# A change to a kernel

A Trainium2 kernel in Tile. Each change is traced through the code before it is run; then its result is given, and at the end why.

## The inputs

From the reference program:

~~~python
kernel_name = 'mk_gps_d1_gnn_r8_a1f707'
~~~

The reference program's inputs, by name, type and shape:

~~~text
x: float32 [1250, 512]
src: int32 [40000]
dst: int32 [40000]
edge_attr_20: float32 [40000, 20]
edge_attr_3: float32 [40000, 3]
edge_weight: float32 [40000]
L0_gnn_W_in2f_s: float32 [128, 128]
L0_gnn_W_in2f_v: float32 [128, 128]
L0_gnn_Wf1: float32 [20, 128]
L0_gnn_bf1: float32 [128]
L0_gnn_Wf2: float32 [128, 768]
L0_gnn_bf2: float32 [768]
L0_gnn_W1_s: float32 [256, 128]
L0_gnn_W1_v: float32 [256, 128]
L0_gnn_W2_s: float32 [128, 128]
L0_gnn_W2_v: float32 [128, 128]
L0_mix_Wq: float32 [512, 512]
L0_mix_bq: float32 [512]
L0_mix_Wk: float32 [512, 512]
L0_mix_bk: float32 [512]
L0_mix_Wv: float32 [512, 512]
L0_mix_bv: float32 [512]
L0_mix_Wo: float32 [512, 512]
L0_mix_bo: float32 [512]
L0_mix_gamma: float32 [512]
L0_mix_beta: float32 [512]
L0_ffn_router_w: float32 [8, 512]
L0_ffn_w_gate: float32 [8, 512, 1024]
L0_ffn_w_up: float32 [8, 512, 1024]
L0_ffn_w_down: float32 [8, 1024, 512]
~~~

## The kernel

This version passes the check below. Parts that the changes do not touch are left out, as marked.

~~~python
import math
from contextlib import ExitStack
import concourse.bass as bass
import concourse.tile as tile
from concourse import mybir
from concourse.masks import make_identity
from concourse.ap import dram_disjoint_views
from concourse._compat import with_exitstack
F32 = mybir.dt.float32
F32R = mybir.dt.float32r
BF16 = mybir.dt.bfloat16
F16 = mybir.dt.float16
I32 = mybir.dt.int32
AF = mybir.ActivationFunctionType
OP = mybir.AluOpType
AX = mybir.AxisListType
PSUM = bass.MemoryType.PSUM
DRAM = bass.MemoryType.DRAM
P = 128
N = 1250
D = 512
C = 128
E = 40000
NT = (N + P - 1) // P
NCH = (E + P - 1) // P
GC = 4
GL = 8
LE = GL * P
NG = (E + LE - 1) // LE
WN = 42
R1 = N + P
OV = 6 * P
RO = 3 * R1
RS = 39 * P
MW = 8 * 128 + 16
RBF = 20
NH = 8
NE = 8
HID = 1024
NB = 3
SB = NT
NS = NE * SB
LN_EPS = 1e-5
LOG2 = math.log(2.0)
# ... lines 45 to 50 stand in the diff
@with_exitstack
def gps_layer(ctx: ExitStack, tc: tile.TileContext, a, out):
    nc = tc.nc
    V, S, T, G = nc.vector, nc.scalar, nc.tensor, nc.gpsimd
    consts = ctx.enter_context(tc.tile_pool(name="consts", bufs=1))
    dram = ctx.enter_context(tc.tile_pool(name="dram", bufs=1, space=DRAM))
    def row_bcast(pool, name, width):
        t = pool.tile([P, width], F32, name=name + "_b")
        nc.sync.dma_start(t, bass.AP(tensor=a[name].tensor, offset=a[name].offset,
# ... lines 60 to 63 left out
    ident = consts.tile([P, P], F32, name="ident")
    make_identity(nc, ident)
    jp = consts.tile([P, P], I32, name="jp")
    G.iota(jp, pattern=[[1, P]], base=0, channel_multiplier=-1)
    lower = consts.tile([P, P], F32, name="lower")
    V.tensor_scalar(lower, jp, 0.0, None, op0=OP.is_lt)
    trash_i = consts.tile([P, 1], I32, name="trash_i")
    G.iota(trash_i, pattern=[[0, 1]], base=N, channel_multiplier=1)
# ... lines 72 to 74 left out
    V.tensor_scalar(place, trash, -float(N), None, op0=OP.add)
# ... lines 76 to 78 left out
    V.tensor_scalar(trash1, trash, 1.0, None, op0=OP.add)
    num_i = consts.tile([P, P], I32, name="num_i")
    G.iota(num_i, pattern=[[1, P]], base=0, channel_multiplier=0)
    num = consts.tile([P, P], F32, name="num")
    V.tensor_copy(num, num_i)
    before = consts.tile([P, P], BF16, name="before")
    V.tensor_scalar(before, jp, 0.0, None, op0=OP.is_gt)
    ones_b = consts.tile([P, P], BF16, name="ones_b")
    V.memset(ones_b, 1.0)
    first_i = consts.tile([P, NE], I32, name="first_i")
    G.iota(first_i, pattern=[[SB * P, NE]], base=0, channel_multiplier=0)
    first_slot = consts.tile([P, NE], F32, name="first_slot")
    V.tensor_copy(first_slot, first_i)
    e_i = consts.tile([P, NE], I32, name="e_i")
    G.iota(e_i, pattern=[[-1, NE]], base=NE, channel_multiplier=0)
    e_rank = consts.tile([P, NE], F32, name="e_rank")
    V.tensor_copy(e_rank, e_i)
    zd = dram.tile([N, D], F32, name="zd")
    table = dram.tile([N, D], F32, name="table")
    tab3 = dram.tile([3, N, D], BF16, name="tab3")
    sums = dram.tile([RS, MW], F32, name="sums")
    sum_views = dram_disjoint_views(sums, 3)
    f_hi = dram.tile([RBF, NCH * P], F32, name="f_hi")
    f_lo = dram.tile([RBF, NCH * P], F32, name="f_lo")
    rel_d = dram.tile([NG, LE], BF16, name="rel_d")
    to_d = dram.tile([P, NCH], F16, name="to_d")
    yb_d = dram.tile([9, NCH * P], BF16, name="yb_d")
    def rsqrt(pool, r, v, width, n=P):
        y = pool.tile([P, width], F32, name="rs_y")
        S.activation(y[:n], v, AF.Ln)
        S.activation(y[:n], y[:n], AF.Exp, scale=-0.5)
        h = pool.tile([P, width], F32, name="rs_h")
        V.tensor_mul(h[:n], y[:n], y[:n])
        V.tensor_mul(h[:n], h[:n], v)
        V.tensor_scalar(h[:n], h[:n], -0.5, 1.5, op0=OP.mult, op1=OP.add)
        V.tensor_mul(r, y[:n], h[:n])
    def norm_stats(pool, src):
# ... lines 116 to 123 left out
        V.tensor_scalar(ve, mv[:, :, 1], LN_EPS, None, op0=OP.add)
# ... lines 125 to 127 left out
    def normed(dst, src, mv, r, t):
        n = rows(t)
        V.tensor_scalar(dst, src, mv[:n, t, 0:1], r[:n, t:t + 1],
                        op0=OP.subtract, op1=OP.mult)
    def softplus_shifted(pool, dst, src, n, w, bias=None, scale=1.0):
        b = 0.0 if bias is None else bias
        u = pool.tile([P, w], F32, name="sp_u")
        S.activation(u[:, :n], src, AF.Abs, bias=b, scale=scale)
        S.activation(u[:, :n], u[:, :n], AF.Exp, scale=-1.0)
        S.activation(u[:, :n], u[:, :n], AF.Ln, bias=one, scale=1.0)
        r = pool.tile([P, w], F32, name="sp_r")
        if bias is None:
            V.tensor_scalar(r[:, :n], src, scale, 0.0, op0=OP.mult, op1=OP.max)
        else:
            V.tensor_scalar(r[:, :n], src, bias, 0.0, op0=OP.add, op1=OP.max)
        return lambda: V.scalar_tensor_tensor(dst, u[:, :n], -LOG2, r[:, :n],
                                              op0=OP.add, op1=OP.add)
    ep = ExitStack()
    epool = ep.enter_context(tc.tile_pool(name="epool", bufs=1))
    ry0 = epool.tile([P, NCH], F32, name="ry0")
    yc = epool.tile([P, NCH, 3], F32, name="yc")
    to_f = epool.tile([P, NCH], F32, name="to_f")
    row_i = epool.tile([P, NCH], I32, name="row_i")
    jb_i = epool.tile([1, NG], I32, name="jb_i")
    bad_i = epool.tile([1, 1], I32, name="bad_i")
    p2s = ExitStack()
    k2 = {}
    def edge_constants():
        p2 = p2s.enter_context(tc.tile_pool(name="p2", bufs=1, side="right"))
        k2['w1r'] = w1r = p2.tile([96, C], F32, name="w1r")
        V.memset(w1r, 0.0)
        yield
        for o in (0, 32, 64):
# ... lines 161 to 166 stand in the diff
        V.tensor_copy(w1s, w1r)
        V.tensor_sub(w1s[64:96], w1r[64:96], w1s[64:96].bitcast(F32))
        k2['stack'] = stack = []
        for k in range(3):
            st = p2.tile([96, LE], F32R, name=f"st{k}")
            V.memset(st.bitcast(F32), 1.0)
            stack.append(st)
# ... lines 174 to 191 left out
        k2['half'] = half = p2.tile([P, 1], F32, name="half")
        V.memset(half, 0.5)
        wn_i = p2.tile([P, 1], I32, name="wn_i")
# ... lines 195 to 209 left out
    p1x, psx, p1wx, mx = (ExitStack() for _ in range(4))
    p1w = p1wx.enter_context(tc.tile_pool(name="p1w", bufs=2, side="right"))
    p1 = p1x.enter_context(tc.tile_pool(name="p1", bufs=1))
    ptw = p1x.enter_context(tc.tile_pool(name="ptw", bufs=2))
    ps1 = psx.enter_context(tc.tile_pool(name="ps1", bufs=3, space=PSUM))
# ... lines 215 to 219 left out
    def advance():
        for j in list(jobs):
            if next(j, j) is j:
                jobs.remove(j)
            fill()
    with ExitStack() as top, ExitStack() as kvx:
# ... lines 226 to 230 left out
        w_in = p1.tile([P, 2, 2, C], F32R, name="w_in")
        wq = [p1w.tile([P, D], F32, name=f"wq{j}", bufs=1) for j in range(4)]
        wk, wv = (p1.tile([P, 2, 4, D], F32R, name=k) for k in ("wk", "wv"))
        kv = p1.tile([P, 4, P], F32, name="kv")
        nil = p1.tile([1, 2 * (P + 2)], F32R, name="nil")
        vts = [p1.tile([P, 4, P + 2], F32, name=f"vt{k}") for k in range(2)]
        pkv = [ps1kv.tile([P, 2, P + 2], F32, name=f"pkv{k}") for k in range(2)]
        bad = p1.tile([P, 2], F32, name="bad")
        ZW = MW // 8
        zero = p1.tile([P, ZW], F32, name="zero")
        def zero_sums(k):
            nc.sync.dma_start(
                sums[k * P:(k + 1) * P, :].rearrange("p (j c) -> p j c", j=8),
                zero[:, None, :].to_broadcast([P, 8, ZW]))
        def start():
            to_i = p1.tile([P, 2, NCH], I32, name="to_i")
            yield
            nc.sync.dma_start(to_i[:, 1], a["to_n"])
            nc.sync.dma_start(to_i[:, 0], a["to_pc"])
            G.memset(zero, 0.0)
            G.memset(kv, 0.0)
            G.memset(ksum, 0.0)
            V.memset(nil.bitcast(F32), 0.0)
            for vt in vts:
                V.memset(vt[:, :, P:], 1.0)
            for k in range(2):
                T.matmul(pkv[k].rearrange("p j c -> p (j c)"), nil[:, :P], nil,
                         start=True, stop=False)
            yield
            yield
            to_h = p1.tile([P, NCH], F16, name="to_h")
            V.tensor_copy(to_h, to_i[:, 1])
            V.tensor_copy(to_f, to_i[:, 0])
            yield
            nc.sync.dma_start(to_d, to_h)
        def product(ps, n, lhs, rhs, b):
            h = slice(64 * (b // 2), 64 * (b // 2) + 64)
            T.matmul(ps[:n], ones_r[h, :n], bias_r[h, b % 2, :], start=True, stop=False)
            k = 0
            for l, r_ in PASSES:
                for j in range(4):
                    k += 1
                    T.matmul(ps[:n], lhs[:, l, j, :n], rhs[:, r_, j, :], start=False, stop=(k == 12))
# ... lines 274 to 278 left out
        def split_weights(parts, eng):
            raws = {}
            todo = [(dst, j, src) for dst, k in parts for j, src in enumerate(blocks(k))]
            for i in range(0, len(todo) + 2, 2):
# ... lines 283 to 287 left out
                for k in (i - 2, i - 1):
                    if 0 <= k < len(todo):
                        dst, j, _ = todo[k]
                        raw = raws.pop(k)
                        S.copy(dst[:, 0, j, :], raw)
                        eng.tensor_sub(dst[:, 1, j, :], raw, dst[:, 0, j, :].bitcast(F32))
        def small_weights():
# ... lines 295 to 299 left out
            G.memset(b_raw, 0.0)
# ... lines 301 to 317 left out
            with tc.tile_pool(name="pf", bufs=2, side="right") as pf:
# ... lines 319 to 350 left out
        def by_feature(t, got):
            n = rows(t)
            zT = p1w.tile([P, 2, 4, P], F32R, name="zT", bufs=4)
            ps = ps1.tile([P, 4, P], F32, name="ps")
# ... lines 355 to 364 left out
        def elu1(dst, ps, n, low=V):
# ... lines 366 to 373 left out
        def node(t):
# ... lines 375 to 391 left out
            pt = ps1.tile([P, 4, C], F32, name="ps")
# ... lines 393 to 402 left out
            S.activation(tb[:n], pt[:n].rearrange("p j c -> p (j c)"), AF.Copy,
                         scale=1.0 / math.sqrt(C))
            yield
            nc.sync.dma_start(table[t * P:t * P + n, :], tb[:n])
            for l in range(3):
                t3 = p1w.tile([P, D], BF16, name="t3", bufs=3)
                S.copy(t3[:n], tb[:n])
                yield
                nc.sync.dma_start(tab3[l, t * P:t * P + n, :], t3[:n])
                if l < 2:
                    G.tensor_sub(tb[:n], tb[:n], t3[:n])
                    yield
        def values_out():
            while len(keyed) < NT:
                yield
            for j in range(4):
                for h in range(2):
                    b = slice(64 * h, 64 * h + 64)
                    (V.tensor_copy, S.copy)[h](kv[b, j, b], pkv[j // 2][b, j % 2, b])
                    (V.tensor_copy, S.copy)[h](ksum[b, j, h:h + 1], pkv[j // 2][b, j % 2, P:P + 1])
            ws = [p1w.tile([P, D], F32, name="w_raw", bufs=4) for _ in range(4)]
# ... lines 424 to 426 left out
            pkt = ps1.tile([P, 4, P], F32, name="ps")
            for j in range(4):
                T.transpose(pkt[:, j, :], kv[:, j, :], ident)
            yield
            kvt = p1.tile([P, 4, P], F32, name="kvt")
            S.copy(kvt, pkt)
            yield
            for j in range(4):
                po = ps1.tile([P, D], F32, name="ps")
                T.matmul(po, kvt[:, j, :], ws[j], start=True, stop=True)
                S.copy(kvo[:, j, :], po)
                yield
            for w, src in zip(wq, blocks("Wq")):
                nc.sync.dma_start(w, src)
            valued.append(True)
        pos = p1.tile([P, 2], F16, name="pos")
        cnt = p1.tile([P, NCH, 4], F32, name="cnt")
        CB = P // 2
        pcs = ps1c.tile([P, 2, CB, 4], F32, name="pcs")
        QC = 10
        ids_of, eqs = {}, {}
        def counted(k):
            for j0, j1, lo, hi in ((0, 2, 0, NCH), (2, 3, 0, NCH - 1), (3, 4, 2, NCH)):
                u0, u1 = max(lo, k * CB), min(hi, (k + 1) * CB)
                S.copy(cnt[:, u0:u1, j0:j1], pcs[:, k % 2, u0 - k * CB:u1 - k * CB, j0:j1])
        def load_ids(q):
            lo, hi = max(q - 1, 0), min(q + QC + 2, NCH)
            ids = ptw.tile([P, (QC + 3) * P], F16, name="ids", bufs=3)
            nc.sync.dma_start(ids[:, :(hi - lo) * P],
                              bass.AP(tensor=to_d.tensor, offset=to_d.offset + lo * P,
                                      ap=[[0, P], [1, (hi - lo) * P]]))
            ids_of[q] = ids
        def compare(d):
            q = d // QC * QC
            lo = max(q - 1, 0)
            a0, a1 = max(d - 1, 0), min(d + 3, NCH)
            eq = ptw.tile([P, 4, P], F16, name="eq", bufs=2 * EQ)
            V.tensor_scalar(eq[:, :a1 - a0, :].rearrange("p c e -> p (c e)"),
                            ids_of[q][:, (a0 - lo) * P:(a1 - lo) * P],
                            to_f[:, d:d + 1], None, op0=OP.is_equal)
            eqs[d] = eq
            if d % QC == QC - 1 and d + 1 + 2 * QC < NCH:
                load_ids(d + 1 + 2 * QC)
        def count(d):
            eq, a0 = eqs.pop(d), max(d - 1, 0)
            for c, k in ((d, 0), (d - 1, 2), (d + 2, 3)):
                if 0 <= c < NCH:
                    w = 2 if k == 0 else 1
                    T.matmul(pcs[:, c // CB % 2, c % CB, k:k + w], eq[:, c - a0, :], pos[:, :w],
                             start=True, stop=True)
            if d % CB == 1 and d > CB:
                counted(d // CB - 1)
        def fill():
            if fills[0] < fills[1]:
                compare(fills[0])
                fills[0] += 1
        def same_targets():
            V.memset(pos, 1.0)
            V.tensor_copy(pos[:, 1:2], place)
            V.memset(cnt[:, :, 2:4], 0.0)
            for k in range(3):
                load_ids(k * QC)
            yield
            yield
            done = 0
            while done < NCH:
                ready_to = max(fills[0] - 1, done)
                while fills[0] < fills[1]:
                    fill()
                if fills[0] == NCH:
                    ready_to = NCH
# ... lines 498 to 506 left out
            while not ready:
                yield
            yield from targets()
        def targets():
            pt_ = top.enter_context(tc.tile_pool(name="pt", bufs=1, side="right"))
            own_i = pt_.tile([P, 2, NCH], I32, name="own_i")
            nc.sync.dma_start(own_i, bass.AP(tensor=a["base"].tensor, offset=a["base"].offset,
                                             ap=[[0, P], [1, 2 * NCH]]))
            two = pt_.tile([P, NCH], F32, name="two")
            V.tensor_scalar(two, cnt[:, :, 1], -0.5, place, op0=OP.mult, op1=OP.add)
# ... lines 517 to 522 left out
            V.scalar_tensor_tensor(near, near, 0.5, two, op0=OP.is_gt, op1=OP.mult)
# ... lines 524 to 526 left out
            V.scalar_tensor_tensor(many, cnt[:, :, 0], 2.5, near, op0=OP.is_gt, op1=OP.add)
            pm = ps1.tile([P, NCH], F32, name="ps")
            T.matmul(pm, before, many, start=True, stop=True)
            pt = ps1.tile([P, NCH], F32, name="ps")
# ... lines 531 to 540 left out
            slot = pt_.tile([P, NCH], F32, name="slot")
# ... lines 542 to 551 left out
            pb = ps1.tile([P, 1], F32, name="ps")
# ... lines 553 to 577 left out
        def directions():
            pd = top.enter_context(tc.tile_pool(name="pd", bufs=1, side="right"))
# ... lines 580 to 620 left out
            pd = top.enter_context(tc.tile_pool(name="pd", bufs=1, side="right"))
# ... lines 622 to 661 left out
        FW = RBF * NCH // FP
        flat = [d.rearrange("k e -> (k e)").rearrange("(p w) -> p w", p=P)
                for d in (a["fT"], f_hi[:, :], f_lo[:, :])]
        def features(pfp):
            fs = {}
            for q in range(FP + 2):
                if q >= 2:
                    cols = slice((q - 2) * FW, (q - 1) * FW)
# ... lines 670 to 672 left out
                    fs[q] = [pfp.tile([P, FW], F32 if k == "fr" else F32R, name=k)
                             for k in ("fr", "fh", "fl")]
                    nc.sync.dma_start(fs[q][0], flat[0][:, q * FW:(q + 1) * FW])
                if 1 <= q <= FP:
                    fr, fh, fl = fs[q - 1]
# ... lines 678 to 706 left out
    w1r, w1s, w2r, w2s, b2r, b2s, half, win_no, sel, stack = (
# ... lines 708 to 710 left out
    with p1wx, p2s, tc.tile_pool(name="ps2", bufs=2, space=PSUM) as ps2:
        p2x = ExitStack()
        p2w = p2x.enter_context(tc.tile_pool(name="p2w", bufs=2))
# ... lines 714 to 716 left out
        def load_group(g):
            lo = g * LE
# ... lines 719 to 725 left out
            yr = p2w.tile([9, LE], BF16, name="yr", bufs=3)
            nc.sync.dma_start(yr[:, :w], yb_d[:, lo:lo + w])
            j = nc.values_load(jb_i[0:1, g:g + 1], engines=[mybir.EngineType.SP],
                               min_val=0, max_val=N - WN,
                               skip_runtime_bounds_check_because="it is clamped to that above")
            t3 = p2w.tile([W3, D], BF16, name="t3", bufs=3)
            tv = p2w.tile([W3, C], F32, name="tv", bufs=3)
            for k in range(3):
                nc.sync.dma_start(t3[k * WN:(k + 1) * WN, :], tab3[k, bass.ds(j, WN), :])
                nc.sync.dma_start(tv[k * WN:(k + 1) * WN, :],
                                  table[bass.ds(j, WN), (k + 1) * C:(k + 2) * C])
            groups[g] = (st, rb, yr, t3, tv)
        def hots_start(g):
            _, rb, _, _, _ = groups[g]
            w = min(LE, NCH * P - g * LE)
            ha = p2w.tile([W3, LE], BF16, name="ha")
            V.tensor_scalar(ha[:, :w], rb[:, :w], win_no[:W3], None, op0=OP.is_equal)
            hb = p2w.tile([W3, LE], F32, name="hb")
            hots[g] = (ha, hb)
        def half_w(hg):
            return min(GC * P, NCH * P - hg * GC * P)
        def hots_y(hg):
            g, o = hg // 2, (hg % 2) * GC * P
            w = half_w(hg)
            ha, hb = hots[g]
            yr = groups[g][2]
            py = ps2.tile([P, GC * P], F32, name="ph", bufs=1)
            T.matmul(py[:W3, :w], sel.rearrange("k i n -> k (i n)"), yr[:, o:o + w],
                     start=True, stop=True)
            pyb[hg] = py
        def hots_b(hg):
            g, o = hg // 2, (hg % 2) * GC * P
            w = half_w(hg)
            ha, hb = hots[g]
            V.tensor_mul(hb[:, o:o + w], ha[:, o:o + w], pyb.pop(hg)[:W3, :w])
        def hidden_units(hg):
            st, o = groups[hg // 2][0], (hg % 2) * GC * P
            w = half_w(hg)
# ... lines 764 to 781 stand in the diff
            hidden[hg] = hs
        def products(c):
            hg, k = divmod(c, GC)
            g = hg // 2
            cols = slice(k * P, (k + 1) * P)
            eo = slice((c % GL) * P, (c % GL + 1) * P)
            pw = ps2.tile([P, 4, C], F32, name="pw")
            hs = hidden[hg]
            pwf = pw.rearrange("p j f -> p (j f)")
            T.matmul(pwf, ones_r[0:64], b2s, start=True, stop=False)
            for x_, y_ in ((1, 0), (0, 1), (0, 0)):
                T.matmul(pwf, hs[:, x_, cols], w2s[:, y_], start=False, stop=(x_ + y_ == 0))
            filt[c] = pw
            pg = ps2.tile([P, 4, C], F32, name="pg")
            _, _, _, t3, tv = groups[g]
# ... lines 797 to 799 left out
        def dots(hg, k):
            c = hg * GC + k
            if c >= NCH:
                return
            if k == 0:
                dotp[hg] = ps2.tile([P, GC, C], F32, name="pd")
            eo = slice((c % GL) * P, (c % GL + 1) * P)
            T.matmul(dotp[hg][:, k, :], hots[hg // 2][1][:, eo], groups[hg // 2][4],
                     start=True, stop=True)
        scaled, whole = {}, {}
        def scale(c):
            w = p2w.tile([P, 4, C], F32, name="w", bufs=3)
            S.activation(w, filt.pop(c), AF.Copy, scale=ry0[:, c:c + 1])
            scaled[c] = w
        def messages(c):
            w, pg, pd = scaled.pop(c), took.pop(c), dotp[c // GC]
            m = p2w.tile([P, 9 * C + 16], F32, name="m", bufs=5)
            mb = m[:, :9 * C].rearrange("p (j f) -> p j f", j=9)
            G.tensor_copy(m[:, 9 * C:], to_f[:, c:c + 1].to_broadcast([P, 16]))
# ... lines 819 to 830 stand in the diff
                out_offset=bass.IndirectOffsetOnAxis(ap=row_i[:, c:c + 1], axis=0),
                in_=m[:, C:], in_offset=None, compute_op=OP.add)
        def attend(t):
            n = rows(t)
            new = lambda: ps2.tile([P, D], F32, name="pa", bufs=1)
            def transposed(parts):
                pt = new()
                for j, part in enumerate(parts):
                    T.transpose(pt[:, j * P:j * P + n], part, ident[:n, :n])
# ... lines 840 to 872 stand in the diff
                T.matmul(pden[:n, 2 * j:2 * j + 2], qT[:, j, :n], ksum[:, j, :],
                         start=True, stop=True)
            yield
            den = p1w.tile([P, NH], F32, name="den")
            V.tensor_scalar(den[:n], pden[:n, :NH], 1e-6, None, op0=OP.max)
            V.reciprocal(den[:n], den[:n])
            q = qf.rearrange("p (h d) -> p h d", h=NH)
# ... lines 880 to 889 stand in the diff
            V.tensor_add(x[:n, t, :], po[:n], x[:n, t, :])
        def attention():
            for t in range(NT):
                yield from attend(t)
        NHG = (NCH + GC - 1) // GC
        load_group(0)
        load_group(1)
        hots_start(0)
        for hg in range(2):
            hots_y(hg)
            hots_b(hg)
        first = [hidden_units(hg) for hg in range(2)]
# ... lines 902 to 917 stand in the diff
                load_group(c // GL + 2)
            if c + 1 < NCH:
# ... lines 920 to 937 stand in the diff
            pass
        mx.close()
        p2x.close()
        pl = p2x.enter_context(tc.tile_pool(name="pl", bufs=2))
        def add_first(o, idc, k, dst):
            px = ps2.tile([P, P], F32, name="ph", bufs=1)
            idb = pl.tile([P, P], F32, name="idb")
            V.tensor_copy(idb, idc.to_broadcast([P, P]))
            T.transpose(px, idb, ident)
            same = pl.tile([P, P], F32, name="same")
            V.tensor_scalar(same, px, idc, None, op0=OP.is_equal)
            scr = pl.tile([P, P], F32, name="scr")
            cn = pl.tile([P, 1], F32, name="cn")
            V.scalar_tensor_tensor(scr, px, idc, lower, op0=OP.is_equal, op1=OP.mult, accum_out=cn)
            off = pl.tile([P, 1], F32, name="off")
            V.tensor_sub(off, trash, idc)
            V.scalar_tensor_tensor(off, cn, 0.5, off, op0=OP.is_gt, op1=OP.mult)
            ri = pl.tile([P, 1], I32, name="ri")
            V.scalar_tensor_tensor(ri, off, float(k * R1), idc, op0=OP.add, op1=OP.add)
            acc = pl.tile([P, MW], F32, name="acc")
            V.memset(acc[:, 8 * C:], 0.0)
            for hf in range(2):
                pa = ps2.tile([P, 4 * C], F32, name="pw")
                T.matmul(pa, same, o[:, hf * 512:(hf + 1) * 512], start=True, stop=True)
                S.copy(acc[:, hf * 512:(hf + 1) * 512], pa)
            G.indirect_dma_start(out=dst[:, :],
                                 out_offset=bass.IndirectOffsetOnAxis(ap=ri[:, 0:1], axis=0),
                                 in_=acc, in_offset=None, compute_op=OP.add)
        with tc.manual_schedule():
            late = []
            for b in range(OV // P):
                o = pl.tile([P, MW], F32, name="o", bufs=OV // P)
                nc.sync.dma_start(o, sums[RO + b * P:RO + (b + 1) * P, :])
                late.append(o)
            for b, o in enumerate(late):
                idc = pl.tile([P, 1], F32, name="idc")
                V.tensor_scalar(idc, o[:, 8 * C:8 * C + 1], float(N - 1), None, op0=OP.min)
                add_first(o[:, :8 * C], idc, b % 3, sum_views[b % 3])
        bad_v = nc.values_load(bad_i[0:1, 0:1], min_val=0, max_val=4 * P)
        with tc.If(bad_v > 0):
            zs = pl.tile([P, MW], F32, name="zs")
# ... lines 979 to 985 stand in the diff
            with tc.For_i(0, NCH, 1) as c:
                nc.sync.dma_start(fr[:RBF, :], a["fT"][:, bass.ds(c * P, P)])
                fi = pl.tile([P, 1], I32, name="fi_s")
                nc.sync.dma_start(fi, a["from_g"].rearrange("g e -> (g e)")[bass.ds(c * P, P)]
                                  .rearrange("(p o) -> p o", o=1))
                yk, rk, tk = (pl.tile([P, w], F32, name=f"{k}_s")
                              for k, w in (("yk", 3), ("rk", 1), ("tk", 1)))
                V.tensor_copy(yk, yc[:, bass.ds(c, 1), :].rearrange("p o i -> p (o i)"))
# ... lines 994 to 1005 stand in the diff
                w = pl.tile([P, 4, C], F32, name="w_s")
                S.activation(w, pw, AF.Copy, scale=rk)
                g = pl.tile([P, 4, C], F32, name="g_s")
                G.indirect_dma_start(out=g.rearrange("p j f -> p (j f)"), out_offset=None,
                                     in_=table[:, :],
                                     in_offset=bass.IndirectOffsetOnAxis(ap=fi[:, 0:1], axis=0))
                m = pl.tile([P, 9, C], F32, name="m_s")
                dot = pl.tile([P, C], F32, name="dot_s")
                V.tensor_mul(m[:, 0:2, :], g[:, 0:1, :].to_broadcast([P, 2, C]), w[:, 0:2, :])
                V.tensor_mul(m[:, 6:9, :], g[:, 1:4, :], w[:, 3:4, :].to_broadcast([P, 3, C]))
                V.tensor_scalar(dot, g[:, 1, :], yk[:, 0:1], None, op0=OP.mult)
                for i in (1, 2):
                    V.scalar_tensor_tensor(dot, g[:, 1 + i, :], yk[:, i:i + 1], dot,
                                           op0=OP.mult, op1=OP.add)
                V.scalar_tensor_tensor(m[:, 2, :], dot, 1.0 / math.sqrt(3.0), w[:, 2, :],
                                       op0=OP.mult, op1=OP.mult)
                for i in range(3):
                    V.tensor_scalar(m[:, 3 + i, :], m[:, 0, :], yk[:, i:i + 1], None, op0=OP.mult)
# ... lines 1024 to 1026 left out
    with tc.tile_pool(name="p3", bufs=1) as p3, \
            tc.tile_pool(name="p3w", bufs=2) as p3w, \
            tc.tile_pool(name="ps3", bufs=8, space=PSUM) as ps3:
# ... lines 1030 to 1055 left out
                pt = ps3.tile([P, 4, P], F32, name="ps")
# ... lines 1057 to 1059 left out
            p1t = ps3.tile([P, 4, P], F32, name="ps")
# ... lines 1061 to 1068 left out
            po = ps3.tile([P, 4, C], F32, name="ps")
# ... lines 1070 to 1075 left out
    with tc.tile_pool(name="p4", bufs=1) as p4, \
            tc.tile_pool(name="p4w", bufs=2) as p4w, \
            tc.tile_pool(name="ps4", bufs=8, space=PSUM) as ps4:
# ... lines 1079 to 1086 left out
        for t in range(NT):
# ... lines 1088 to 1092 left out
            pt = ps4.tile([P, 4, P], F32, name="ps")
# ... lines 1094 to 1097 left out
            pl = ps4.tile([P, NE], F32, name="ps")
# ... lines 1099 to 1105 left out
        G.iota(dmy_i, pattern=[[P, NT]], base=1, channel_multiplier=1)
# ... lines 1107 to 1109 left out
        V.tensor_scalar(valid, tok, float(N), None, op0=OP.is_le)
        oh = p4.tile([P, 2, NT, NE], F32, name="oh")
        def best(l, k):
# ... lines 1113 to 1117 left out
            first = p4.tile([P, NT], F32, name=f"first{k}")
# ... lines 1119 to 1133 left out
        mb = p4.tile([P, NT + 1, NE], BF16, name="mb")
        V.memset(mb, 0.0)
        V.tensor_add(mb[:, :NT], oh[:, 0], oh[:, 1])
        pos = ps4.tile([P, NT + 1, NE], F32, name="ps")
        T.matmul(pos, before, mb, start=True, stop=False)
# ... lines 1139 to 1142 left out
        slots = p4.tile(shape, F32, name="slots")
# ... lines 1144 to 1147 left out
        slot = p4.tile([P, 2, NT], F32, name="slot")
# ... lines 1149 to 1153 left out
        V.tensor_scalar(si, si, 7, None, op0=OP.arith_shift_right)
        row = p4.tile([P, 2, NT], F32, name="row")
# ... lines 1156 to 1160 left out
        with tc.tile_pool(name="p4t", bufs=1) as p4t:
# ... lines 1162 to 1176 left out
            pid = ps4.tile([P, NS], F32, name="ps")
            for i in range(2 * NT):
                T.matmul(pid, at_row[:, i, :], id_blk[:, i, :], start=(i == 0), stop=(i == 2 * NT - 1))
            pwt = ps4.tile([P, NS], F32, name="ps")
# ... lines 1181 to 1185 left out
        ids = p4.tile([P, NS], F32, name="ids")
# ... lines 1187 to 1190 left out
        V.tensor_scalar(off, ids, 0.0, trash1, op0=OP.is_equal, op1=OP.mult)
# ... lines 1192 to 1199 left out
        with tc.tile_pool(name="p5w", bufs=10) as p5w, \
                tc.tile_pool(name="p5r", bufs=3) as p5r, \
                tc.tile_pool(name="p5", bufs=1) as p5, \
                tc.tile_pool(name="p5x", bufs=2) as p5x:
# ... lines 1204 to 1212 left out
            for e in range(NE):
                xT = p5x.tile([P, 2, 4, CAP], F32R, name="xT")
                for b in range(NB):
# ... lines 1216 to 1218 left out
                    pt = ps4.tile([P, 4, P], F32, name="ps")
                    for j in range(4):
                        T.transpose(pt[:, j, :], xg[:, j * P:(j + 1) * P], ident)
                    cols = slice(b * P, (b + 1) * P)
# ... lines 1223 to 1225 left out
                for c in range(4):
# ... lines 1227 to 1229 left out
                    for h in range(2):
                        q = 2 * c + h
                        hs = slice(h * P, (h + 1) * P)
                        pg, pu = (ps4.tile([P, 512], F32, name="ps") for _ in range(2))
# ... lines 1234 to 1247 left out
                for b in range(NB):
                    s = e * SB + b
                    cols = slice(b * P, (b + 1) * P)
                    py = ps4.tile([P, D], F32, name="ps")
# ... lines 1252 to 1270 left out
        with tc.If(most > NB), tc.tile_pool(name="p6", bufs=1) as p6:
            for e in range(NE):
                nb = nc.values_load(nbi[0:1, e:e + 1], min_val=0, max_val=SB)
                with tc.For_i(NB, nb, 1) as b:
# ... lines 1275 to 1284 left out
                    pt = ps4.tile([P, 4, P], F32, name="ps")
                    for j in range(4):
                        T.transpose(pt[:, j, :], xg[:, j * P:(j + 1) * P], ident)
                    xT = p6.tile([P, 4, P], F32, name="xT")
                    S.copy(xT, pt)
                    act = p6.tile([P, 8, P], F32, name="act")
                    for q in range(8):
                        hs = slice(q * P, (q + 1) * P)
                        pg, pu = (ps4.tile([P, P], F32, name="ps") for _ in range(2))
                        for ps, w in ((pg, wg), (pu, wu)):
                            for j in range(4):
                                T.matmul(ps, w[:, j, hs], xT[:, j, :], start=(j == 0), stop=(j == 3))
                        S.activation(act[:, q, :], pg, AF.Silu)
                        V.tensor_mul(act[:, q, :], pu, act[:, q, :])
                    py = ps4.tile([P, D], F32, name="ps")
# ... lines 1300 to 1302 left out
                    V.tensor_scalar(y, py, wt, None, op0=OP.mult)
                    add_rows(y, ai[:, 0:1])
def kernel(**inputs):
    import numpy as np
    import concourse.bacc as bacc
    from concourse.bass_utils import run_bass_kernel_spmd
    i = {k: np.asarray(v) for k, v in inputs.items()}
    def by_chunk(v, fill):
        v = v.reshape(E, -1)
        padded = np.full((NCH * P, v.shape[1]), fill, v.dtype)
        padded[:E] = v
        return np.ascontiguousarray(
            padded.reshape(NCH, P, v.shape[1]).transpose(1, 0, 2)).reshape(P, -1)
    def in_order(v, n, fill):
        v = v.reshape(E, -1)
        padded = np.full((n, v.shape[1]), fill, v.dtype)
        padded[:E] = v
        return padded
    src, dst = i["src"], i["dst"]
    to = np.concatenate([src, np.arange(N + P - (NCH * P - E), N + P, dtype=src.dtype)])
    group, chunk = np.arange(3 * WN), np.arange(NCH)
    arrays = {
        "x": i["x"],
        "from_g": np.pad(dst, (0, NG * LE - E), mode="edge").reshape(NG, LE),
        "to_pc": to.reshape(NCH, P).T,
        "to_n": to.reshape(P, NCH),
        "fT": in_order(i["edge_attr_20"], NCH * P, 0.0).T,
        "r_pc": by_chunk(i["edge_attr_3"], 1.0),
        "r_n": in_order(i["edge_attr_3"], NCH * P, 1.0).reshape(P, -1),
# ... lines 1332 to 1337 stand in the diff
        "Wf2_o": i["L0_gnn_Wf2"][:, :4 * C].reshape(C, 2, C, 2).transpose(0, 1, 3, 2)
                 .reshape(C, 4, C)[:, [2, 0, 1, 3]].reshape(C, 4 * C),
        "bf2_o": i["L0_gnn_bf2"][:4 * C].reshape(2, C, 2).transpose(0, 2, 1)
                 .reshape(4, C)[[2, 0, 1, 3]].reshape(1, 4 * C),
        "rwT": i["L0_ffn_router_w"].T,
# ... lines 1343 to 1349 left out
    arrays = {f"in_{k}": np.ascontiguousarray(v) for k, v in arrays.items()}
# ... lines 1351 to 1358 left out
~~~

## The check

Each version is built for the chip and then run in the instruction-level simulator with its race detector on. The run must end, and the outputs must be finite and agree with the reference within bounds. A version can fail by a data race, a semaphore race, a deadlock, NaN or inf, wrong values, a read of memory that it has not written, or a refusal by the build. The simulator fills memory that was never written with NaN and refuses most reads of bytes that still belong to an earlier tile. Tile gives a tile its slot at its first write; tiles of one tag take their slots in the order in which the code first writes them, while other ready work may be reordered; a deadlock over slots is found when the kernel is built.

## Change 1, to the kernel above

~~~diff
--- before.py
+++ after.py
@@ -45,6 +45,7 @@
 Y0 = 1.0 / math.sqrt(4.0 * math.pi)
 Y1 = math.sqrt(3.0 / (4.0 * math.pi))
 BIG = 1.0e30
+HIGH = 40.0
 NPIECES = [(0, 512), (512, 1024), (1024, N)]
 def rows(t):
     return min(P, N - t * P)
@@ -161,6 +162,7 @@
             nc.sync.dma_start(w1r[o:o + RBF, :], a["Wf1"])
             if o != 32:
                 nc.sync.dma_start(w1r[o + RBF:o + RBF + 1, :], a["bf1"])
+                nc.sync.dma_start(w1r[o + RBF + 1:o + RBF + 2, :], a["shift"])
         yield
         yield
         k2['w1s'] = w1s = p2.tile([96, C], F32R, name="w1s")
@@ -764,18 +766,14 @@
             ph = ps2.tile([P, GC * P], F32, name="ph", bufs=1)
             T.matmul(ph[:, :w], w1s, st[:, o:o + w], start=True, stop=True)
             u = p2w.tile([P, GC * P], F32, name="u")
-            S.activation(u[:, :w], ph[:, :w], AF.Abs)
+            S.activation(u[:, :w], ph[:, :w], AF.Exp)
+            yield
+            S.activation(u[:, :w], u[:, :w], AF.Ln, bias=half)
             yield
             h = p2w.tile([P, GC * P], F32, name="h")
-            V.tensor_scalar(h[:, :w], ph[:, :w], 0.0, None, op0=OP.max)
-            S.activation(u[:, :w], u[:, :w], AF.Exp, scale=-1.0)
-            yield
-            S.activation(u[:, :w], u[:, :w], AF.Ln, bias=half, scale=0.5)
-            yield
-            G.tensor_add(h[:, :w], h[:, :w], u[:, :w])
-            yield
-            yield
-            hs = p2w.tile([P, 2, GC * P], F32R, name="hs", bufs=4)
+            V.scalar_tensor_tensor(h[:, :w], u[:, :w], HIGH, ph[:, :w], op0=OP.min, op1=OP.max)
+            yield
+            hs = p2w.tile([P, 2, GC * P], F32R, name="hs", bufs=3)
             S.copy(hs[:, 0, :w], h[:, :w])
             yield
             V.tensor_sub(hs[:, 1, :w], h[:, :w], hs[:, 0, :w].bitcast(F32))
@@ -819,12 +817,12 @@
             V.tensor_mul(mb[:, 0:2, :], pg[:, 0:1, :].to_broadcast([P, 2, C]), w[:, 0:2, :])
             V.tensor_mul(mb[:, 6:9, :], pg[:, 1:4, :], w[:, 3:4, :].to_broadcast([P, 3, C]))
             V.tensor_mul(mb[:, 2, :], pd[:, c % GC, :], w[:, 2, :])
-            V.tensor_scalar(mb[:, 3, :], mb[:, 0, :], yc[:, c, 0:1], None, op0=OP.mult)
             whole[c] = m
         def added(c):
             m = whole.pop(c)
             mb = m[:, :9 * C].rearrange("p (j f) -> p j f", j=9)
-            for i in (1, 2):
+            G.tensor_scalar(mb[:, 5, :], mb[:, 0, :], yc[:, c, 2:3], None, op0=OP.mult)
+            for i in (0, 1):
                 S.activation(mb[:, 3 + i, :], mb[:, 0, :], AF.Copy, scale=yc[:, c, i:i + 1])
             G.indirect_dma_start(
                 out=sum_views[c % 3][:, :],
@@ -840,33 +838,37 @@
                 return pt.rearrange("p (j c) -> p j c", j=4)[:, :, :n]
             def product(ps, lhs, rhs, b):
                 T.matmul(ps[:n], ones_r[64:, :n], bias_r[64:, b], start=True, stop=False)
-                for o in range(0, D, D // 2):
-                    for j in range(4):
-                        cols = slice(o, o + D // 2)
-                        T.matmul(ps[:n, cols], lhs[:, j, :n], rhs[j][:, cols],
-                                 start=False, stop=(o > 0 and j == 3))
+                yield
+                for k in range(16):
+                    j, cols = k % 4, slice(k // 4 * P, k // 4 * P + P)
+                    T.matmul(ps[:n, cols], lhs[:, j, :n], rhs[j][:, cols],
+                             start=False, stop=(k == 15))
+                    yield
+                    if k % 4 == 3:
                         yield
             vec = x[:n, t, C:D].rearrange("p (c i) -> p i c", i=3)
             pt = transposed([x[:n, t, 0:C]] + [vec[:, i, :] for i in range(3)])
             yield
             xT = p1w.tile([P, 4, P], F32, name="zT", bufs=4)
             S.copy(xT[:, :, :n], pt)
+            yield
             yield
             pq = new()
             yield from product(pq, xT, wq, 0)
             e = p1w.tile([P, D], F32, name="elu_e")
             S.activation(e[:n], pq[:n], AF.Exp)
             yield
-            G.tensor_scalar(e[:n], e[:n], 1.0, None, op0=OP.min)
-            yield
+            V.tensor_scalar(e[:n], e[:n], 1.0, None, op0=OP.min)
             qf = p1w.tile([P, D], F32, name="kb", bufs=4)
             V.scalar_tensor_tensor(qf[:n], pq[:n], 0.0, e[:n], op0=OP.max, op1=OP.add)
             yield
+            yield
             heads = [qf[:n, j * P:(j + 1) * P] for j in range(4)]
             pt = transposed(heads)
             yield
             qT = p1w.tile([P, 4, P], F32, name="zT", bufs=4)
             S.copy(qT[:, :, :n], pt)
+            yield
             yield
             pden = new()
             for j in range(4):
@@ -880,10 +882,13 @@
             G.tensor_mul(q[:n], q[:n], den[:n, :, None].to_broadcast([n, NH, 64]))
             yield
             yield
+            yield
+            yield
             pt = transposed(heads)
             yield
             qT = p1w.tile([P, 4, P], F32, name="zT", bufs=4)
             S.copy(qT[:, :, :n], pt)
+            yield
             yield
             po = new()
             yield from product(po, qT, [kvo[:, j, :] for j in range(4)], 1)
@@ -902,16 +907,14 @@
         while first:
             first = [f for f in first if next(f, f) is not f]
             advance()
-        for _ in hidden_units(2):
-            advance()
         for k in range(GC):
             dots(0, k)
         products(0)
         scale(0)
         while jobs:
             advance()
-        running = []
         attending = attention()
+        hid = iter(())
         for c in range(NCH):
             hg, k = divmod(c, GC)
             if c % GL == 0 and c // GL + 2 < NG:
@@ -920,18 +923,20 @@
                 products(c + 1)
                 scale(c + 1)
             dots(hg + 1, k)
+            if k == 0 and hg % 2 == 0 and hg // 2 + 1 < NG:
+                hots_start(hg // 2 + 1)
+            if k == 0 and hg + 2 < NHG:
+                hots_y(hg + 2)
+            if k == 2 and hg + 2 < NHG:
+                hid = hidden_units(hg + 2)
+                next(hid)
+            next(attending, None)
+            if k == 1 and hg + 2 < NHG:
+                hots_b(hg + 2)
             messages(c)
             if c > 0:
                 added(c - 1)
-            if k == 0 and hg + 3 < NHG:
-                running.append(hidden_units(hg + 3))
-            running = [r for r in running if next(r, r) is not r]
-            if k == 0 and hg % 2 == 0 and hg // 2 + 1 < NG:
-                hots_start(hg // 2 + 1)
-            if k == 2 and hg + 2 < NHG:
-                hots_y(hg + 2)
-            if k == 3 and hg + 2 < NHG:
-                hots_b(hg + 2)
+            next(hid, None)
             next(attending, None)
         added(NCH - 1)
         for _ in attending:
@@ -979,7 +984,7 @@
             V.memset(zs, 0.0)
             nc.sync.dma_start(sums[:, :].rearrange("(t p) c -> p t c", p=P),
                               zs[:, None, :].to_broadcast([P, RS // P, MW]))
-            fr = pl.tile([RBF + 1, P], F32, name="fr_s")
+            fr = pl.tile([RBF + 2, P], F32, name="fr_s")
             V.memset(fr, 1.0)
             one_r = pl.tile([1, P], F32, name="one_s")
             V.memset(one_r, 1.0)
@@ -994,12 +999,11 @@
                 V.tensor_copy(rk, ry0[:, bass.ds(c, 1)])
                 V.tensor_copy(tk, to_f[:, bass.ds(c, 1)])
                 ph = ps2.tile([P, P], F32, name="ph", bufs=1)
-                T.matmul(ph, w1r[:RBF + 1, :], fr, start=True, stop=True)
+                T.matmul(ph, w1r[:RBF + 2, :], fr, start=True, stop=True)
                 u, h = (pl.tile([P, P], F32, name=f"{k}_s") for k in ("u", "h"))
-                S.activation(u, ph, AF.Abs)
-                S.activation(u, u, AF.Exp, scale=-1.0)
-                S.activation(u, u, AF.Ln, bias=half, scale=0.5)
-                V.scalar_tensor_tensor(h, ph, 0.0, u, op0=OP.max, op1=OP.add)
+                S.activation(u, ph, AF.Exp)
+                S.activation(u, u, AF.Ln, bias=half)
+                V.scalar_tensor_tensor(h, u, HIGH, ph, op0=OP.min, op1=OP.max)
                 pw = ps2.tile([P, 4, C], F32, name="pw")
                 T.matmul(pw.rearrange("p j f -> p (j f)"), h, w2r, start=True, stop=False)
                 T.matmul(pw.rearrange("p j f -> p (j f)"), one_r, b2r[0:1], start=False, stop=True)
@@ -1332,6 +1336,7 @@
         "w_pc": by_chunk(i["edge_weight"], 0.0),
         "base": np.stack([chunk % 3 * R1, ((chunk + 1) % 3 - chunk % 3) * R1]).astype(np.int32),
         "win_no": np.resize(group % WN, P).astype(np.int32).reshape(P, 1),
+        "shift": np.full((1, C), -LOG2, np.float32),
         "sel": (group[None, :] // WN == np.arange(9)[:, None] % 3).astype(np.float32),
         "Wf1": i["L0_gnn_Wf1"],
         "bf1": i["L0_gnn_bf1"].reshape(1, C),
~~~

### Trace

**1. Inventory.**
- `HIGH = 40.0`: a new constant.
- `edge_constants`: a third DMA, from `a["shift"]`, into `w1r` row o+21 for o = 0 and 64.
- `hidden_units`: Abs/Exp/Ln/add becomes Exp, Ln with bias `half`, then min/max. PSUM tag `ph` (bufs 1) is read later than before; `hs` goes from 4 bufs to 3.
- `messages`/`added`: row 3 leaves VectorE, row 5 goes to GpSimd, rows 3 and 4 to ScalarE.
- - `attend`: `product` runs in 16 matmuls over 128-column pieces, there are more yields, and the min on `e` moves from G to V.
- Preamble: `hidden_units(2)` is gone.
- Main loop: `hots_start`, `hots_y`, `hots_b` and `hidden_units` are re-timed, with two `attending` steps per chunk.
- Fallback: `fr` has 22 rows and the same new formula.
- Host: the `"shift"` array, (1, 128) filled with -LOG2.

**2. Shift rows.** Does row 21 of the moving operand hold ones? `V.memset(st.bitcast(F32), 1.0)` fills all 96 rows. The feature load in `load_group` is left out, but the existing bias scheme has 20 feature rows per block at 0, 32 and 64 with row o+20 as one. Nothing printed suggests that row o+21 is overwritten. The destination `w1r[o+21:o+22, :]` is [1,128], matching the host array. `V.memset(w1r, 0.0)` precedes the DMAs, and Tile tracks the overlapping write. `V.tensor_copy(w1s, w1r)` follows them. The block at 64 becomes `w1r - w1s`, so rows 21 and 85 give the rounded shift plus its residual. Hence ph = z - ln 2. The dictionary that builds `a` is left out; the arrays are prefixed generically by `f"in_{k}"`.

**3. Formula.** Exp(ph) = e^z/2. Adding 0.5 and taking Ln gives ln((1+e^z)/2) = softplus(z) - ln 2, the old value. Then comes max(min(u, 40), ph). For moderate z, u ≥ z - ln 2 = ph, so u survives; for very large z, ph is the right limit. Could Exp overflow? That needs ph above about 88, far from a layer over 20 radial features. At very negative z, Ln sees 0.5, which is finite. `half` is [P,1] filled with 0.5 and is an existing operand. The `scalar_tensor_tensor` has one PSUM tensor input, `ph`, and one SBUF input, `u`; the Trainium skill's PSUM page allows at most one PSUM tensor input to a VectorE instruction.

**4. The single `ph` slot in the preamble.** `first` holds generators 0 and 1. Round 1 emits matmul ph0, Exp0, matmul ph1, Exp1; round 2 emits Ln0, Ln1; round 3 emits the V op reading ph0, then the one reading ph1. So ph1's first write needs ph0's release, which needs Ln0, and Ln0 comes after Exp1 in code on ScalarE. Is that a cycle? Under strict program order it would be: Exp1 → matmul 1 → release of ph0 → V0 → Ln0 behind Exp1. However, this section shows no `manual_schedule`; in the printed lines that appears only around the `late` block, with 714 to 716 among the lines not shown. Tile may place other ready work ahead: Exp1 is not ready, while Ln0 needs only u0. `u` and `h` have two slots, first written in order 0, 1. So Ln0 and V0 go ahead, ph0 is released, and ph1 proceeds. This leaves the main residual risk, without a cycle among the true dependencies.

**5. `ph` in the loop.** With hg = 0: k=0 `hots_y(2)` writes py; k=1 `hots_b(2)` reads it; k=2 `next(hid)` writes ph and runs Exp, then the end-of-body `next` runs Ln; k=3 runs the min/max, the last read. At hg = 1, k=0, `hots_y(3)` takes the slot. Uses alternate without overlap in code order, and the same holds for every hg.

**6. Does `hidden` arrive in time?** Generator yields: Exp | Ln | min/max | copy | sub and `hidden[hg]=hs`. Calls: k=2 twice, k=3, next k=0, next k=1, where it finishes. Hidden 2 is complete at c=5; `products(8)` is issued at c=7. Middle, hg=40: started at c=162, complete at c=165, first wanted at c=167. Last: NCH=313 and NHG=79; hg=76 starts hidden 78 at c=306, ends at c=309, and `products(312)` is at c=311. `hid` is replaced only at k=2, after it has ended. Hidden 0 and 1 come from the preamble, and `hid = iter(())` covers c=0 and 1.

**7. `hs` with three slots.** Hidden hg+2 is copied at hg+1, k=0, taking the slot of hg-1, whose last reader `products(4hg-1)` was issued at c=4hg-2. No shortage.

**8. Hots and groups.** At c=8g, `hots_start(g+1)` precedes `hots_y(2g+2)`, which reads `hots[g+1]`: the key exists. ha/hb slots of g-1: `products(8g-1)` ran at c=8g-2 and `dots(2g-1, 3)` at hg=2g-2. `dots(hg+1)` needs `hots_b(hg+1)`, done at hg-1, k=1, or in the preamble for hg+1=1. Group g+1 was loaded at c=8(g-1), or in the preamble. For `st`, load of g+2 reuses the tile of g-1, whose last hidden matmul was at hg=2g-3. The end: `hots_start(39)` at hg=76 with NG=40, w=128; `hots_y(78)` has w=128. All in range.

**9. Messages.** `added` writes row 5 on GpSimd and rows 3 and 4 on ScalarE from row 0, so 3, 4, 5 are covered as before, ahead of the indirect DMA of `m[:, C:]`. All operands are SBUF, so the GpSimd PSUM ban is not met. A [P,1] scalar operand for GpSimd's tensor_scalar is not ruled out by the skill. Row 0 was written by V; Tile supplies the wait. `m` has five buffers.

**10. Attention.** `product` opens with one `start=True` matmul over all 512 columns, setting the bits of the whole bank; 16 matmuls then accumulate four each over 128-column pieces, j = 0..3 per piece, with stop only on the last. No second start clears a partial sum. Per the PSUM page, a matmul without `first_mm` adds where the bit is set. `pa` has one slot, and each tile's last reader precedes the next first write: S.copy before pq, and the qf op before the next transpose. `e` on V is SBUF in place. Leftover steps drain in `for _ in attending`.

**11. Fallback.** `fr` [22,P] is all ones with rows 0..19 loaded; `w1r[:22]` carries bias and shift in rows 20 and 21. Partition counts match. The formula equals step 3.

**12. Weighing.** No slot, index or formula fault was found. The riskiest new access is the late read of `ph` by `V.scalar_tensor_tensor(h[:, :w], u[:, :w], HIGH, ph[:, :w], ...)` with one slot: in the loop the k=3 step precedes the next `hots_y`, and in the preamble Ln0 depends only on u0 and may be placed ahead. If that reordering failed, the result would be a deadlock at build. The forecast is a pass.

Verdict before the run: it passes the check (chance of passing: 83 in 100).

### Result

The version deadlocked.

~~~text
DeadlockException: Deadlock detected!
Tile ph_3283 (needed by I-3284, InstMatmult from kernel.py::767) is waiting for a slot of tag 'ph' (without tag= or offset=, a tile's tag is its name) of pool 'ps2' (bufs=1); all of that tag's slots are held by ph_3279.
If the tiles on a line above must be live at the same time, raise bufs= for their tag or give some of them another tag.
  line 1360, in kernel: with tile.TileContext(nc) as tc:
~~~

## Trying a fix

Step 4 found this cycle, then dismissed it. I-3284 from line 767 is the second matmul of the preamble, `ph_3279` the first tile, `ph_3283` the second. The repair must emit one generator's `ph` read before the other's matmul; driving them in turn does that.

~~~diff
--- before.py
+++ after.py
@@ -904,8 +904,7 @@
             hots_y(hg)
             hots_b(hg)
-        first = [hidden_units(hg) for hg in range(2)]
-        while first:
-            first = [f for f in first if next(f, f) is not f]
-            advance()
+        for hg in range(2):
+            for _ in hidden_units(hg):
+                advance()
         for k in range(GC):
             dots(0, k)
~~~

With the generators in turn, Exp, Ln and the min/max of the first are all emitted before the second matmul on `ph`, so its release waits on nothing behind that matmul. In the loop, uses of `ph` already alternate. The preamble calls `advance()` eight times or so, and `while jobs` drains the rest. The risk is a left-out job that depends on the timing, or a second fault that the deadlock hid, such as wrong values from the new formula. Chance of passing: 84 in 100.

The patched version passed the check.

The pass confirms that emitting the first read of `ph` before the second matmul removes the deadlock; the patched version was not run on a chip. The sentence in the try that the repair must emit one generator's `ph` read before the other's matmul is too strict: the kernel before the change emitted its second matmul first and passed. The cycle of step 4 goes away if the first generator's Ln stands ahead of the second's Exp on ScalarE. The patch cures the fault for the check. It gives up the interleaving of the two preamble generators, and also puts the first one's copy and subtraction ahead in code, more than the slot needs. The printed loop already alternates its uses of `ph`, so it needs no mend.

## Why change 1 failed

Where each engine's instructions stay in code order, the last reader of a single-slot tile must not need an instruction that stands, on its engine, behind one that waits for the slot's next tile. Here the min/max that reads the first `ph` needs the first generator's Ln, which stands on ScalarE behind the second generator's Exp, and that Exp waits for the second matmul. Before the change the interleaving was safe: `V.tensor_scalar(h[:, :w], ph[:, :w], 0.0, None, op0=OP.max)` needed nothing that stands on ScalarE behind the second generator's Abs. That Ln was not moved ahead of the blocked Exp follows from the reported deadlock; the printed lines do not show why.

On a chip. The build stops while the instructions are being ordered, so no program exists and nothing reaches a chip.

The trace in hindsight. Step 4 wrote out the cycle and then dismissed it: "Tile may place other ready work ahead". That other ready work may be reordered was treated as a promise that the scheduler would rescue this code order. The step rested on seeing no `manual_schedule` in the printed section while noting that 714 to 716 were not shown. Step 12 repeated the reliance, though it named the deadlock as the result if the reordering failed.

Comparing the two versions of `hidden_units` would have shown what the change took away: a last use of `ph` on VectorE that was independent of the Exp and Ln on ScalarE. The sequence in step 4 should have ended the trace there. Steps 5 to 8 hold; in the loop each `ph` tile's reader does precede the next write, and the patched version left that loop as it was.

To carry over. When a change makes the last read of a single-slot tile depend on a later instruction of another engine, walk every place that interleaves two users of that tag in code order, and do not dismiss a cycle found there unless the code shows that Tile is free to reorder around it and would do so.
